# A change to a kernel

A Trainium2 kernel in raw Bass. Each change is traced through the code before it is run; then its result is given, and at the end why.

## The inputs

From the reference program:

~~~python
kernel_name = 'mk_sandwich_d2_jaxref_r8_1a3faf'
~~~

The reference program's inputs, by name, type and shape:

~~~text
L0_attn_x: float32 [1, 2048, 128]
L0_attn_WQ: float32 [128, 128]
L0_attn_WK: float32 [128, 128]
L0_attn_WV: float32 [128, 128]
L0_attn_WO: float32 [128, 128]
L0_ffn_fast_b: float32 [16, 16]
L0_ffn_w_fc: float32 [512, 128]
L0_ffn_w_proj: float32 [128, 512]
L0_ffn_u: float32 [512, 16]
L0_ffn_v: float32 [16, 128]
L0_ffn_gate: float32 []
L1_attn_W_in: float32 [512, 128]
L1_attn_conv_w: float32 [256, 1, 4]
L1_attn_conv_b: float32 [256]
L1_attn_W_x: float32 [96, 256]
L1_attn_W_dt: float32 [256, 64]
L1_attn_b_dt: float32 [256]
L1_attn_A_log: float32 [256, 16]
L1_attn_D_param: float32 [256]
L1_attn_W_out: float32 [128, 256]
L1_ffn_W: float32 [128, 128]
L1_ffn_b: float32 [128]
L1_ffn_lora_down: float32 [4, 100]
L1_ffn_lora_up: float32 [50, 4]
L1_ffn_down_aux: float32 [100, 128]
L1_ffn_up_aux: float32 [128, 50]
~~~

## The kernel

This version passes the check below. Parts that the changes do not touch are left out, as marked.

~~~python
from contextlib import ExitStack
import numpy as np
import concourse.bass as bass
from concourse import mybir
ALU = mybir.AluOpType
ACT = mybir.ActivationFunctionType
AX = mybir.AxisListType
F32 = mybir.dt.float32
BF16 = mybir.dt.bfloat16
I32 = mybir.dt.int32
P = 128
S = 2048
D = 128
HEADS, DK = 16, 8
TILES = S // P
CW = 512
CHUNKS = S // CW
TPC = CW // P
QUADS = HEADS // 4
UNITS = CHUNKS * QUADS
HIDDEN, RANK = 512, 16
HT = HIDDEN // P
DI, NST, DTR, CONV = 256, 16, 64, 4
HALVES = DI // P
LR, DDIM, UDIM = 4, 100, 50
EPS = 1e-5
MASKED = -1.0e30
LOWEST = -3.0e38
ROUND = 6
# ... lines 30 to 37 stand in the diff
    ctx = ExitStack()
    with ctx:
        def sb(name, shape, dt=F32):
# ... lines 41 to 51 stand in the diff
        xTc = [xT[:, 4 + CW * c:4 + CW * (c + 1)] for c in range(CHUNKS)]
        stats = sb("stats", [P, 2 * TILES, 6])
        moments = sb("moments", [P, NORMS * TILES, 2])
        lnvar = sb("lnvar", [P, NORMS * TILES])
        rstd = sb("rstd", [P, NORMS * TILES])
        nrm = sb("nrm", [P, 2, TPC, D])
# ... lines 58 to 69 stand in the diff
        maxparts = sb("maxparts", [P, 2, TPC, 4, 3], BF16)
        maxT = sb("maxT", [12, 2, CW], BF16)
        oT = sb("oT", [P, 2, CW])
        resid = oT
        rsum = sb("rsum", [P, 2, TPC, 4])
        attn = sb("attn", [P, 2, TPC, D])
        attnT = sb("attnT", [P, CW])
        sub = xT[:, 4:].rearrange("p (i e) -> p i e", e=D)
        xc = arena_q[:, 0:4096].rearrange("p (h t) -> p h t", h=2)
        sz = arena_q[:, 4096:8192].rearrange("p (h t) -> p h t", h=2)
        delta = arena_k[:, 0:4096].rearrange("p (h t) -> p h t", h=2)
        dxc = arena_k[:, 4096:8192].rearrange("p (h t) -> p h t", h=2)
# ... lines 82 to 91 left out
        bc_mid = flat[0:96, S + CW:S + 2 * CW]
        bc_r = flat[0:96, S + 2 * CW:S + 4 * CW].bitcast(F32)
        dtl = flat[0:DTR, S + 4 * CW:S + 8 * CW].bitcast(F32).rearrange("p (a t) -> p a t", a=2)
        sp_a, sp_b = ring[:, 0:2, :], ring[:, 2:4, :]
        carry = sb("carry", [P, HALVES, NST])
        relu = probs[:, 0, :, :]
        relu2 = probs[:, 1:3, :, :]
        ident = sb("ident", [P, P])
# ... lines 100 to 106 stand in the diff
        w_pj = probs[:, 0, 1, :]
        fb = sb("fb", [RANK, RANK])
        w_u = sb("w_u", [P, HT, RANK])
        w_v = sb("w_v", [RANK, D])
        gate = sb("gate", [P, 1])
        w_in = probs[:, 0, 2, :].rearrange("p (m e) -> p m e", m=4)
        conv_w = sb("conv_w", [P, HALVES, CONV])
        conv_b = sb("conv_b", [P, HALVES])
# ... lines 115 to 126 left out
        tern_fc = attn[:, 0, :, :]
        tern_pj = attn[:, 1, :, :].rearrange("p i e -> p (i e)")
# ... lines 129 to 160 left out
        two_ones = float(np.array([0x3F803F80], np.uint32).view(np.float32)[0])
# ... lines 162 to 167 left out
        scratch = nc.dram_tensor("split_parts", (2, 3, P, S), BF16, kind="Internal").ap()
# ... lines 169 to 172 left out
        consts = sem("consts")
# ... lines 174 to 186 left out
        stacked = [sem(f"stacked{c}") for c in range(CHUNKS)]
        pads = sem("pads")
        scores_ps, scores_max = sem("scores_ps"), sem("scores_max")
        max_parts, maxT_ps, maxT_done = sem("max_parts"), sem("maxT_ps"), sem("maxT_done")
        max_rows = [sem(f"max_rows{i}") for i in range(2)]
        sT_ps, exp_done, pv_done, pv_taken = sem("sT_ps"), sem("exp_done"), sem("pv_done"), sem("pv_taken")
        oT_ps, attn_done, attnT_ps, attnT_done = sem("oT_ps"), sem("attn_done"), sem("attnT_ps"), sem("attnT_done")
        wo_ps, sub_done = sem("wo_ps"), sem("sub_done")
        x1_done, x2_done, x3_done, x4_done = (sem(f"x{i}_done") for i in range(1, 5))
        fc_ps, relu_done, relu2_done, pj_ps = sem("fc_ps"), sem("relu_done"), sem("relu2_done"), sem("pj_ps")
        pre_ps, silu_done = sem("pre_ps"), sem("silu_done")
        dtl_ps, dtl_done, bc_ps, bcs_done = sem("dtl_ps"), sem("dtl_done"), sem("bc_ps"), sem("bcs_done")
        dt_ps, sp_a_done, sp_exp, sp_ln, delta_done, dxc_done = (sem(n) for n in ("dt_ps", "sp_a_done", "sp_exp", "sp_ln", "delta_done", "dxc_done"))
        bt_ps, diag_done, bm_ps, bnd_b_done, bnd_abs, bnd_exp, bnd_done = (sem(n) for n in ("bt_ps", "diag_done", "bm_ps", "bnd_b_done", "bnd_abs", "bnd_exp", "bnd_done"))
        over_done, over_ps, flag_done = sem("over_done"), sem("over_ps"), sem("flag_done")
        b_ps, c_ps, c_done, decay_done, bu_done, h_done, hc_done, hc_used = (
            sem(n) for n in ("b_ps", "c_ps", "c_done", "decay_done", "bu_done", "h_done", "hc_done", "hc_used"))
        y_done, yout_ps, fin_ps, stored = (sem(n) for n in ("y_done", "yout_ps", "fin_ps", "stored"))
# ... lines 205 to 218 stand in the diff
            i, _, g = pieces[v][p]
            return CW if g < unit[v][0] else P * (i + 1)
        def deal_pieces():
# ... lines 222 to 228 stand in the diff
                    room.append(room[-1] + queries(c, j) + STEP_COST)
            due = {max(step_base[v] - LEAD, 1): piece_base[v + 1] - piece_base[FIRST] for v in range(FIRST, UNITS)}
            at, done = [], 0
            for s in range(STEPS):
                rate = max([(work[n] - work[done]) / (room[t] - room[s]) for t, n in due.items() if t > s] + [0])
                upto = done
                while upto < len(order) and (work[upto + 1] + work[upto]) / 2 - work[done] < rate * (room[s + 1] - room[s]):
                    upto += 1
                upto = max([upto] + [n for t, n in due.items() if t == s + 1])
                at.append(order[done:upto])
                done = upto
            return at
# ... lines 241 to 253 stand in the diff
        EARLY = [LAST_PIECE + 5, LAST_PIECE + 9]
        def in_round(k, lag):
            return 0 <= k - lag < CHUNKS
        Y_LAG, STATS5, NORM5, NORM6, STATS7, NORM7 = 5, 12, 15, 18, 29, 31
        YOUT_AT, RSTD5_AT, RSTD6_AT, XT3_AT, TAKE3_AT, FIN_AT, RSTD7_AT = 4, 7, 8, 9, 12, 12, 15
        block = ctx.enter_context(nc.Block())
        @block.sync
        def _(sp):
            xr = a["L0_attn_x"][0].rearrange("(i p) e -> p i e", p=P)
            for c in range(CHUNKS):
                sp.dma_start(x[:, TPC * c:TPC * (c + 1), :], xr[:, TPC * c:TPC * (c + 1), :]).then_inc(x_in[c], 16)
                if c == 0:
                    for n, w in enumerate(("WQ", "WK", "WV", "WO")):
                        sp.dma_start(w_qkvo[:, n, :], a[f"L0_attn_{w}"]).then_inc(wqkv_in, 16)
            d = lambda dst, src, **k: sp.dma_start(dst, src, **k).then_inc(weights_in, 16)
# ... lines 269 to 282 left out
            d(w_out[:], a["L1_attn_W_out"])
            d(w_l[:], a["L1_ffn_W"])
            d(b_l[0:1, :], a["L1_ffn_b"].rearrange("(a o) -> a o", a=1))
            d(l_down[:], a["L1_ffn_lora_down"])
            d(l_up[:], a["L1_ffn_lora_up"])
            d(d_aux[:], a["L1_ffn_down_aux"])
            d(u_aux[:], a["L1_ffn_up_aux"])
            def stack_q(c):
# ... lines 291 to 303 stand in the diff
                for m in range(2):
                    sp.wait_ge(parts_done, 2 * c + m + 1)
                    sp.dma_start(scratch[m, :, :, CW * c:CW * (c + 1)].rearrange("s p t -> p s t"),
                                 parts[:, c % 2, m, :, :]).then_inc(parts_stored[c], 16)
            store_parts(0)
            sp.wait_ge(parts_stored[0], 32)
            sp.wait_ge(pads, 2)
            stack_q(0)
            store_parts(1)
            stack_k(0)
            sp.wait_ge(parts_stored[1], 32)
            stack_q(1)
            stack_k(1)
            for u, (c, quad) in enumerate(unit):
                if u in (4, 6):
                    store_parts(u // 2)
                    sp.wait_ge(parts_stored[u // 2], 32)
                    stack_k(u // 2)
                for c2 in range(2, CHUNKS):
                    if u in next(t for t in turn_at[step_base[QUADS * (c2 - 1)]:] if t)[:1]:
                        sp.wait_ge(sT_ps, 4 * step_base[QUADS * (c2 - 1)])
# ... lines 325 to 331 stand in the diff
                sp.wait_ge(x4_done, c + 1)
                sp.dma_start(outr[:, TPC * c:TPC * (c + 1), :], x[:, TPC * c:TPC * (c + 1), :]).then_inc(stored, 16)
            sp.wait_ge(stored, 16 * CHUNKS)
        @block.gpsimd
        def _(pool):
            def chained(ins, n):
                ins.then_inc(consts, 1)
                pool.wait_ge(consts, n)
            chained(nc.gpsimd.memset(ident[:], 1.0), 1)
            chained(nc.gpsimd.affine_select(out=ident[:], in_=ident[:], compare_op=ALU.is_equal, fill=0.0, base=0,
                                            pattern=[[-1, P]], channel_multiplier=1), 2)
            nc.gpsimd.memset(ones[:], 1.0).then_inc(consts, 1)
            nc.gpsimd.memset(xT[:, 0:4], 0.0).then_inc(consts, 1)
            nc.gpsimd.tensor_copy(ident_b[:], ident[:]).then_inc(consts, 1)
            nc.gpsimd.memset(mask_kq[:], 0.0).then_inc(consts, 1)
# ... lines 347 to 358 stand in the diff
                chained(nc.gpsimd.affine_select(out=pick[:], in_=pick[:], compare_op=ALU.not_equal, fill=1.0,
                                                base=-32 * g, pattern=[[-1, 2 * NST], [0, P]],
                                                channel_multiplier=1), 12 + g)
            for k in range(ROUNDS):
                if in_round(k, 0):
                    for m in range(HT):
                        pool.wait_ge(relu_done, HT * k + m + 1)
                        if k >= 2:
# ... lines 367 to 382 left out
        def _(pe):
            mm, tr = pe.matmul, pe.transpose
            def transposed_chunk(k, c, src, dst):
                for i in range(TPC):
                    ins = tr(dst[:, P * i:P * (i + 1)], src[:, c % 2, i, :], ident[:, :])
                ins.then_inc(xT_ps[k], 1)
            def qkv(c):
# ... lines 390 to 400 left out
                mm(q_bank(c, 0), w_qkvo[:, 0, :], xTc[c], start=True, stop=True).then_inc(qkv_ps, 1)
                mm(q_bank(c, 1), w_qkvo[:, 1, :], xTc[c], start=True, stop=True).then_inc(qkv_ps, 1)
                for i in range(TPC):
                    ins = mm(bank[3][:, P * i:P * (i + 1)], xTc[c][:, P * i:P * (i + 1)], w_qkvo[:, 2, :],
                             start=(i == 0), stop=(i == TPC - 1), skip_group_check=True)
                ins.then_inc(qkv_ps, 1)
            pe.wait_ge(consts, 2)
# ... lines 408 to 415 left out
            for m in range(HT):
                ins = tr(b0[0:RANK, P * m:P * (m + 1)], w_u[:, m, :], ident[:, :])
            ins.then_inc(prep_pe, 1)
            b1 = slot(1)
            tr(b1[0:RANK, 0:RANK], fb[:, :], ident[0:RANK, 0:RANK])
            tr(b1[0:DDIM, 32:32 + LR], l_down[:, :], ident[0:LR, 0:LR])
            tr(b1[0:LR, 64:64 + UDIM], l_up[:, :], ident[0:UDIM, 0:UDIM])
            tr(b1[0:UDIM, P:2 * P], u_aux[:, :], ident[:, :]).then_inc(prep_pe, 1)
            b2 = slot(2)
            for i in range(2):
                tr(b2[:, P * i:P * (i + 1)], w_in[:, 2 + i, :], ident[:, :])
            for i in range(2):
                ins = tr(b2[:, 2 * P + P * i:3 * P + P * i], w_out[:, P * i:P * (i + 1)], ident[:, :])
            ins.then_inc(prep_pe, 1)
            b3 = slot(3)
            for i in range(2):
                tr(b3[:, P * i:P * i + 96], w_x[:, P * i:P * (i + 1)], ident[0:96, 0:96])
            for i in range(2):
                ins = tr(b3[0:DTR, 2 * P + P * i:3 * P + P * i], w_dt[:, i, :], ident[:, :])
            ins.then_inc(prep_pe, 1)
            qkv(2)
            for g in range(2):
# ... lines 438 to 440 left out
                for k in range(2):
                    for hf in range(HALVES):
                        o = 2 * P * k + P * hf
                        ins = tr(b[:, o:o + P], w_tap[:, 2 * g + k, hf, :], ident[:, :])
# ... lines 445 to 448 left out
            for m in range(HT):
                ins = tr(b6[:, P * m:P * (m + 1)], tern_pj[:, P * m:P * (m + 1)], ident[:, :])
            ins.then_inc(prep_pe, 1)
            b7 = slot(7)
            mm(b7[0:RANK, 0:D], fbT[:, :], w_v[:, :], start=True, stop=True)
            mm(b7[0:LR, P:2 * P], ldT[:, :], d_aux[:, :], start=True, stop=True,
# ... lines 455 to 457 left out
            mm(b8[0:UDIM, 0:D], luT[:, :], r1[:, :], start=True, stop=True).then_inc(prep_pe, 1)
            b9 = slot(9)
            pe.wait_ge(prep_dve, 3)
            for m in range(HT):
                mm(b9[:, P * m:P * (m + 1)], tern_fc[:, m, :], ident[:, :], start=(m == 0), stop=False,
                   skip_group_check=True)
                ins = mm(b9[:, P * m:P * (m + 1)], q1[:, :], uT[:, P * m:P * (m + 1)], start=False,
                         stop=(m == HT - 1), skip_group_check=True)
            ins.then_inc(prep_pe, 1)
            b10 = slot(10)
            pe.wait_ge(prep_act, 9)
            mm(b10[:, 0:D], w_l[:, :], ident[:, :], start=True, stop=False)
            mm(b10[:, 0:D], r2[:, :], uaT[:, :], start=False, stop=True).then_inc(prep_pe, 1)
            pe.wait_ge(xT_done[0], CHUNKS)
            pe.wait_ge(parts_done, 2 * CHUNKS)
            pe.wait_ge(v_taken, CHUNKS)
# ... lines 474 to 503 stand in the diff
                q0 = max(0, P * (j - TPC * c))
                cut = q0 + (CW - q0 + 1) // 2
                lo, hi = (q0, cut) if part == 0 else (cut, CW)
                if part == 0:
                    if j == 0 and u:
                        pe.wait_ge(pv_taken, u)
                    pe.wait_ge(exp_done, 4 * (s + 1))
                for n in range(4):
                    ins = mm(pv_ps[32 * n:32 * n + 32, lo:hi], vaug[:, j, 4 * quad + n, :],
                             probs[:, s % 3, n, lo:hi], start=(j == 0 and part == 0),
                             stop=(j == steps[u] - 1 and part == 1), tile_position=(0, 32 * n),
# ... lines 515 to 548 stand in the diff
                for p in range(len(pieces[u])):
# ... lines 550 to 581 stand in the diff
                if c >= 3:
                    pe.wait_ge(xT_done[2], c - 2)
                transposed_chunk(1, c, xn, bank[0])
                pe.wait_ge(xT_done[1], c + 1)
                for m in range(HT):
                    if HT * c + m >= 2:
                        pe.wait_ge(relu_done, HT * c + m - 1)
                    mm(bank[1 + m % 2], fcT[:, P * m:P * (m + 1)], xTc[c], start=True, stop=True).then_inc(fc_ps, 1)
            def down(c):
# ... lines 591 to 593 left out
                for i in range(TPC):
                    for m in range(HT):
                        ins = mm(bank[3][:, P * i:P * (i + 1)], relu2[:, c % 2, m, P * i:P * (i + 1)], pjT[:, m, :],
                                 start=(i == 0 and m == 0), stop=(m == HT - 1), skip_group_check=True)
                ins.then_inc(pj_ps, 1)
            def in_projection(c):
                pe.wait_ge(xT_done[2], c + 1)
                t0 = 4 + CW * c - (CONV - 1)
                for hf in range(HALVES):
                    if c:
                        pe.wait_ge(sp_a_done, 2 * (c - 1) + hf + 1)
                    for k in range(CONV):
                        ins = mm(bank[4 + hf], tapT[:, k, P * hf:P * (hf + 1)], xT[:, t0 + k:t0 + k + CW],
# ... lines 607 to 611 left out
                for hf in range(HALVES):
                    mm(bank[6 + hf], zT[:, P * hf:P * (hf + 1)], xTc[c], start=True, stop=True).then_inc(pre_ps, 1)
            def mamba_transpose(c):
                pe.wait_ge(xn_done[2], c + 1)
                pe.wait_ge(xT_done[1], min(c + 3, CHUNKS))
                transposed_chunk(2, c, attn, bank[0])
            def x_projection(c):
                pe.wait_ge(silu_done, 4 * c + 3)
                for hf in range(HALVES):
                    ins = mm(bank[6][0:DTR, :], wxT[:, hf, 0:DTR], xc[:, hf, CW * c:CW * (c + 1)],
# ... lines 622 to 624 left out
                for hf in range(HALVES):
                    ins = mm(bank[7][0:96, :], wbcT[:, hf, :], xc[:, hf, CW * c:CW * (c + 1)],
# ... lines 627 to 629 left out
                for hf in range(HALVES):
                    mm(bank[4 + hf], wdtT[:, P * hf:P * (hf + 1)], dtl[:, c % 2, :], start=True,
                       stop=True).then_inc(dt_ps, 1)
                for i in range(TPC):
                    for hf in range(HALVES):
                        t1 = CW * c + P * i
                        ins = mm(bank[6][:, NST * i:NST * (i + 1)], xc[:, hf, t1:t1 + P], wxT[:, hf, DTR:DTR + NST],
                                 start=(i == 0 and hf == 0), stop=(hf == HALVES - 1), skip_group_check=True)
                ins.then_inc(bt_ps, 1)
            def spread_bmax(c):
                pe.wait_ge(diag_done, c + 1)
                for i in range(TPC):
                    ins = mm(bank[6][:, P * i:P * (i + 1)], ones[:, :], diag[:, i, :], start=(i == 0),
                             stop=(i == TPC - 1), skip_group_check=True)
                ins.then_inc(bm_ps, 1)
            for k in range(ROUNDS):
                if in_round(k, 0):
# ... lines 647 to 653 stand in the diff
                if in_round(k, 1):
                    down(k - 1)
                if in_round(k, 2):
                    mamba_transpose(k - 2)
                    in_projection(k - 2)
                    x_projection(k - 2)
            pe.wait_ge(over_done, 1)
            mm(bank[5][0:1, 0:1], over[:, :], ones[:, 0:1], start=True, stop=True).then_inc(over_ps, 1)
            pe.wait_ge(consts, 14)
# ... lines 663 to 666 left out
            def spread_b(n_):
# ... lines 668 to 670 left out
                mm(bank[2 + n_ % 2], pick[:, n, :], bcs[:, CW * c:CW * (c + 1)], start=True,
                   stop=True).then_inc(b_ps, 1)
            def spread_c(n_):
# ... lines 674 to 676 left out
                mm(bank[4 + n_ % 2], pick[:, NST + n, :], bcs[:, CW * c:CW * (c + 1)], start=True,
                   stop=True).then_inc(c_ps, 1)
            def out_projection(c):
                pe.wait_ge(y_done, 2 * (c + 1))
                for i in range(TPC):
                    t1 = CW * c + P * i
                    for hf in range(HALVES):
                        ins = mm(y_bank(c, 0)[:, P * i:P * (i + 1)], sz[:, hf, t1:t1 + P], woutT[:, hf, :],
# ... lines 685 to 689 left out
            def last_linear(c):
                pe.wait_ge(xT_done[3], c + 1)
                pe.wait_ge(x3_done, c + 1)
                for i in range(TPC):
                    mm(y_bank(c, 0)[:, P * i:P * (i + 1)], xTc[c][:, P * i:P * (i + 1)], wlT[:, :],
                       start=(i == 0), stop=False, skip_group_check=True)
                    ins = mm(y_bank(c, 0)[:, P * i:P * (i + 1)], ones[0:1, :], b_l[0:1, :],
# ... lines 697 to 701 left out
            for n_ in range(CHUNKS * NST):
                c, n = divmod(n_, NST)
                for hf in range(HALVES):
# ... lines 705 to 708 left out
                    mm(y_bank(c, hf), ident[:, :], hc_ring[m % NH], start=(n == 0),
# ... lines 710 to 722 left out
        def _(act):
# ... lines 724 to 730 left out
            def take_xT(k, c, src):
                act.wait_ge(xT_ps[k], c + 1)
                f(xTc[c], src, ACT.Copy).then_inc(xT_done[k], 1)
# ... lines 734 to 737 left out
            def take_qkv(c):
# ... lines 739 to 741 left out
                for m in range(2):
                    act.wait_ge(qkv_ps, 3 * c + m + 1)
                    f(parts[:, c % 2, m, 0, :], q_bank(c, m), ACT.Copy).then_inc(hi_done, 1)
                act.wait_ge(qkv_ps, 3 * c + 3)
                act.wait_ge(consts, 10)
                f(vaug[:, TPC * c:TPC * (c + 1), :, 0:DK],
                  bank[3].rearrange("p (i h d) -> p i h d", i=TPC, h=HEADS), ACT.Copy).then_inc(v_taken, 1)
            def middle_parts(c):
                for m in range(2):
                    act.wait_ge(resid_done, 2 * c + m + 1)
                    f(parts[:, c % 2, m, 1, :], resid[:, m, :], ACT.Copy).then_inc(mid_done, 1)
# ... lines 753 to 760 left out
            took(f(uT[:, :], prep_bank(0)[0:RANK, :], ACT.Copy))
            act.wait_ge(prep_pe, 2)
            b1 = prep_bank(1)
            f(fbT[:, :], b1[0:RANK, 0:RANK], ACT.Copy)
            f(ldT[:, :], b1[0:DDIM, 32:32 + LR], ACT.Copy)
            f(luT[:, :], b1[0:LR, 64:64 + UDIM], ACT.Copy)
            took(f(uaT[:, :], b1[0:UDIM, P:2 * P], ACT.Copy))
            act.wait_ge(prep_pe, 3)
            b2 = prep_bank(2)
            f(zT[:, :], b2[:, 0:2 * P], ACT.Copy)
            took(f(woutT[:, :, :].rearrange("p h e -> p (h e)"), b2[:, 2 * P:4 * P], ACT.Copy))
# ... lines 772 to 774 left out
            f(wxT[:, :, :], wx_ps[:, :, 0:96], ACT.Copy)
            for g in range(3):
                f(wbcT[:, :, 32 * g:32 * (g + 1)], wx_ps[:, :, DTR:96], ACT.Copy)
            took(f(wdtT[:, :], b3[0:DTR, 2 * P:4 * P], ACT.Copy))
            take_qkv(2)
            middle_parts(1)
            for g in range(2):
                act.wait_ge(prep_pe, 5 + g)
                took(f(tapT[:, 2 * g:2 * g + 2, :].rearrange("p k d -> p (k d)"), prep_bank(4 + g), ACT.Copy))
            take_qkv(3)
            act.wait_ge(prep_pe, 7)
            took(f(pjT[:, :, :].rearrange("p m e -> p (m e)"), prep_bank(6), ACT.Copy))
            act.wait_ge(prep_pe, 8)
            f(q1[:, :], prep_bank(7)[0:RANK, 0:D], ACT.Copy, scale=gate[0:RANK, 0:1])
            took(f(r1[:, :], prep_bank(7)[0:LR, P:2 * P], ACT.Copy))
            act.wait_ge(prep_pe, 9)
            took(f(r2[:, :], prep_bank(8)[0:UDIM, 0:D], ACT.Copy))
            middle_parts(2)
            middle_parts(3)
            act.wait_ge(prep_pe, 10)
            took(f(fcT[:, :], prep_bank(9), ACT.Copy))
            act.wait_ge(prep_pe, 11)
            took(f(wlT[:, :], prep_bank(10)[:, 0:D], ACT.Copy))
            def take_max(u):
# ... lines 799 to 817 stand in the diff
            for u, (c, _) in enumerate(unit):
                for j in range(steps[u]):
                    s_ = step_base[u] + j
                    q0 = max(0, P * (j - TPC * c))
                    for n in range(4):
                        act.wait_ge(sT_ps, 4 * s_ + n + 1)
                        if s_ >= 3:
# ... lines 825 to 832 stand in the diff
                        take_projection(u // QUADS - 1)
                    if s_ in EARLY:
                        for c2 in range(CHUNKS - 1):
                            ln_rstd(1 + EARLY.index(s_), c2)
            take_out(UNITS - 1)
            for k in range(ROUNDS):
                if in_round(k, 0):
                    take_xT(1, k, bank[0])
# ... lines 841 to 871 left out
                if in_round(k, 2):
# ... lines 873 to 885 left out
                    f(dtl[:, c % 2, :], bank[6][0:DTR, :], ACT.Copy).then_inc(dtl_done, 1)
# ... lines 887 to 892 left out
            for n_ in range(CHUNKS * NST):
# ... lines 894 to 897 left out
                f(c_ring[n_ % NC_RING], bank[4 + n_ % 2], ACT.Copy).then_inc(c_done, 1)
# ... lines 899 to 917 left out
        def _(dve):
# ... lines 919 to 946 left out
            def pre_norm(k, j, c):
                if c >= 2:
                    dve.wait_ge(xT_ps[j], c - 1)
                normalised(k, c, x_tile(c), attn if j == 2 else xn).then_inc(xn_done[j], 1)
            def post_norm(k, c, tile_of, done):
                chained(normalised(k, c, tile_of, nrm))
                xs = x[:, TPC * c:TPC * (c + 1), :]
                v.tensor_tensor(xs, xs, nrm[:, c % 2, :, :], ALU.add).then_inc(done, 1)
                dve.wait_ge(done, c + 1)
# ... lines 956 to 984 left out
            v.tensor_reduce(scl[:, 0, 0:HT], w_fc[:, :, :], AX.X, ALU.add, apply_absolute_value=True)
            chained(v.tensor_reduce(scl[:, 0, HT:HT + 1], w_pj[:, :], AX.X, ALU.add, apply_absolute_value=True))
# ... lines 987 to 990 left out
            def ternary(out, w, col):
# ... lines 992 to 996 left out
                chained(v.tensor_tensor(tmp_w[:, 1, 0:n], w, tmp_w[:, 0, 0:n], ALU.add))
# ... lines 998 to 1004 left out
            ins.then_inc(prep_dve, 1)
            dve.wait_ge(act_step, 1)
            chained(v.tensor_scalar(neg_a[:, :, :], neg_a[:, :, :], -1.0, None, ALU.mult))
            v.tensor_reduce(a_max[:, :], neg_a[:, :, :], AX.X, ALU.max).then_inc(prep_dve, 1)
            residual(2)
            low_parts(2)
            residual(3)
# ... lines 1012 to 1030 stand in the diff
                if w_ >= 2:
                    dve.wait_ge(maxT_ps, w_ - 1)
                chained(v.tensor_reduce(rowmax[:, b, :, :], maxcol[:, b, :, :, 0:unit[w_][0] + 1], AX.X, ALU.max))
                chained(v.tensor_scalar(maxparts[:, b, :, :, 0], rowmax[:, b, :, :], -1.0, None, ALU.mult))
                chained(v.scalar_tensor_tensor(maxres[:, b, :, :], rowmax[:, b, :, :], -1.0, maxparts[:, b, :, :, 0],
                                               ALU.mult, ALU.subtract))
                chained(v.tensor_copy(maxparts[:, b, :, :, 1], maxres[:, b, :, :]))
                v.tensor_tensor(maxparts[:, b, :, :, 2], maxres[:, b, :, :], maxparts[:, b, :, :, 1],
# ... lines 1039 to 1045 stand in the diff
                chained(v.reciprocal(rsum[:, u % 2, :, :], o[:, :, :, DK]))
                v.tensor_tensor(attn[:, c % 2, :, 32 * quad:32 * quad + 32].rearrange("p i (n d) -> p i n d", n=4),
                                o[:, :, :, 0:DK],
                                rsum[:, u % 2, :, :].rearrange("p i (n a) -> p i n a", a=1).to_broadcast([P, TPC, 4, DK]),
                                ALU.mult).then_inc(attn_done, 1)
            def attention_stats(c):
                dve.wait_ge(sub_done, c + 1)
                ln_stats(1, c, lambda i: sub[:, TPC * c + i, :])
            def attention_norm(c):
                post_norm(1, c, lambda i: sub[:, TPC * c + i, :], x1_done)
                pre_stats(2, c)
            dve.wait_ge(consts, 10)
            for u in range(FIRST):
                for p in range(len(pieces[u])):
                    piece_max(u, p)
                finish_max(u)
            for u in range(UNITS):
                for j in range(steps[u]):
                    for w_, p in pieces_at[step_base[u] + j]:
                        piece_max(w_, p)
                        if p == len(pieces[w_]) - 1:
                            finish_max(w_)
                    if j == 2 and u:
                        take_heads(u - 1)
                    if step_base[u] + j == EARLY[0]:
# ... lines 1071 to 1074 left out
                    if step_base[u] + j == EARLY[1]:
                        for c in range(2):
                            pre_norm(2, 1, c)
            take_heads(UNITS - 1)
# ... lines 1079 to 1087 left out
            def largest_b(c):
                dve.wait_ge(bt_ps, c + 1)
                chained(v.tensor_reduce(bmax[:, c, :], bank[6][:, 0:TPC * NST].rearrange("p (i n) -> p i n", i=TPC),
                                        AX.X, ALU.max, apply_absolute_value=True))
                if c:
                    dve.wait_ge(bm_ps, c)
                for i in range(TPC):
                    ins = v.tensor_scalar(diag[:, i, :], ident[:, :], bmax[:, c, i:i + 1], None, ALU.mult)
                ins.then_inc(diag_done, 1)
            def take_dt(c):
                for hf in range(HALVES):
                    dve.wait_ge(dt_ps, 2 * c + hf + 1)
                    v.tensor_scalar(sp_a[:, hf, :], bank[4 + hf], b_dt[:, hf:hf + 1], 20.0, ALU.add,
                                    ALU.min).then_inc(sp_a_done, 1)
            def take_delta(c):
                for hf in range(HALVES):
                    dve.wait_ge(sp_ln, 2 * c + hf + 1)
                    v.tensor_scalar(delta[:, hf, CW * c:CW * (c + 1)], sp_a[:, hf, :], 1e-4, 10.0, ALU.add,
# ... lines 1106 to 1116 left out
            def bound_scan(c):
# ... lines 1118 to 1122 left out
                for hf in range(HALVES):
                    ins = v.tensor_tensor_scan(bnd_b[:, hf, :], bnd_a[:, hf, :], bnd_h[:, hf, :],
                                               bnd_c[:, hf:hf + 1] if c else 0.0, ALU.mult, ALU.add)
                chained(ins)
                for hf in range(HALVES):
                    v.tensor_copy(bnd_c[:, hf:hf + 1], bnd_b[:, hf, CW - 1:CW])
                    v.reduce_max(bnd_m[:, c, hf:hf + 1], bnd_b[:, hf, :], AX.X).then_inc(bnd_done, 1)
# ... lines 1130 to 1152 left out
            chained(v.tensor_reduce(bmax[:, 0, 0:1], bnd_m[:, :, :], AX.XY, ALU.max))
# ... lines 1154 to 1178 left out
            def finish_y(c):
                t = slice(CW * c, CW * (c + 1))
                for hf in range(HALVES):
                    dve.wait_ge(hc_used, 2 * NST * (c + 1) - 1 + hf)
                    ins = v.scalar_tensor_tensor(y_a[:, hf, :], xc[:, hf, t], d_par[:, hf:hf + 1], y_bank(c, hf),
                                                 ALU.mult, ALU.add)
# ... lines 1185 to 1226 left out
            def plain_scan(m):
                v.tensor_tensor_scan(h_ring[m % NH], a_ring[m % NA], bu_ring[m // 2 % NB][:, m % 2, :], start_of(m), ALU.mult,
                                     ALU.add).then_inc(h_done, 1)
            def clipped_scan(m):
# ... lines 1231 to 1234 left out
                with dve.Fori(0, CW) as i:
                    v.scalar_tensor_tensor(h_next[:, :], dec[:, bass.ds(i, 1)], h_last[:, 0:1], bu[:, bass.ds(i, 1)],
                                           ALU.mult, ALU.add)
# ... lines 1238 to 1253 left out
def kernel(**inputs):
# ... lines 1255 to 1259 left out
    for name in _INS:
        arr = np.ascontiguousarray(inputs[name]).reshape(np.shape(inputs[name]) or (1, 1))
        arrays[f"in_{name}"] = arr
        aps[name] = nc.dram_tensor(f"in_{name}", arr.shape, mybir.dt.from_np(arr.dtype), kind="ExternalInput").ap()
    aps["out"] = nc.dram_tensor("out_x", (1, S, D), F32, kind="ExternalOutput").ap()
    build(nc, aps)
    return run(nc, [arrays], core_ids=[0]).results[0]["out_x"]
~~~

## The check

Each version is built for the chip and then run in the instruction-level simulator with its race detector on. The run must end, and the outputs must be finite and agree with the reference within bounds. A version can fail by a data race, a semaphore race, a deadlock, NaN or inf, wrong values, a read of memory that it has not written, or a refusal by the build. The simulator fills memory that was never written with NaN and refuses most reads of bytes that still belong to an earlier tile.

## Change 1, to the kernel above

~~~diff
--- before.py
+++ after.py
@@ -30,8 +30,7 @@
 SPLIT_Q = (0, 0, 1, 1, 0, 2)
 SPLIT_K = (0, 1, 0, 1, 2, 0)
 ROWS = ROUND * DK
-PAIR = 2 * ROWS
-AUG = PAIR + 3
+HALF = 64
 NORMS = 8
 H_BOUND = 19.99
 def build(nc, a):
@@ -41,11 +40,12 @@
             return ctx.enter_context(nc.sbuf_tensor(name, shape, dt))
         def sem(name):
             return ctx.enter_context(nc.semaphore(name))
-        bank = [ctx.enter_context(nc.psum_tensor(f"bank{i}", [P, CW], F32))[:, :] for i in range(8)]
+        banks = ctx.enter_context(nc.psum_tensor("bank", [P, 8, CW], F32))
+        bank = [banks[:, i, :] for i in range(8)]
         st_bank = bank[0:3]
-        qk_ps = bank[3:6]
-        pv_ps = bank[6]
-        misc = bank[7]
+        pv_ps = bank[7]
+        def slot_banks(k):
+            return banks[:, 3 + 2 * (k % 2):5 + 2 * (k % 2), :]
         x = sb("x", [P, TILES, D])
         xn = sb("xn", [P, 2, TPC, D])
         xT = sb("xT", [P, 4 + S])
@@ -58,12 +58,11 @@
         arena_q = sb("arena_q", [P, 8192])
         arena_k = sb("arena_k", [P, 8192])
         arena_v = sb("arena_v", [P, 8192])
-        qs = arena_q[:, :].bitcast(BF16).rearrange("p (b h t) -> p b h t", b=2, h=HEADS)
+        qs = arena_q[:, 0:4096].bitcast(BF16).rearrange("p (b h t) -> p b h t", b=2, h=8)
         ks = arena_k[:, :].bitcast(BF16).rearrange("p (h t) -> p h t", h=8)
         vaug = arena_v[:, :].rearrange("p (j h e) -> p j h e", j=TILES, h=HEADS)
         parts = sb("parts", [P, 2, 2, 3, CW], BF16)
         probs = sb("probs", [P, 3, 4, CW])
-        junk = sb("junk", [P, 2, CW], BF16)
         maxcol = sb("maxcol", [P, 2, TPC, 4, CHUNKS])
         rowmax = sb("rowmax", [P, 2, TPC, 4])
         maxres = sb("maxres", [P, 2, TPC, 4])
@@ -100,7 +99,7 @@
         ident_b = sb("ident_b", [P, P], BF16)
         ones = sb("ones", [P, P])
         mask_kq = sb("mask_kq", [P, P], BF16)
-        mask_qk = sb("mask_qk", [P, CW])
+        mask_qk = sb("mask_qk", [P, P], BF16)
         pick = sb("pick", [96, 2 * NST, P], BF16)
         w_qkvo = sb("w_qkvo", [P, 4, D])
         w_fc = probs[:, 0, 0, :].rearrange("p (m e) -> p m e", m=HT)
@@ -205,14 +204,14 @@
         clip_done, carry_set, y_sum, y_clip = (sem(n) for n in ("clip_done", "carry_set", "y_sum", "y_clip"))
         eps_set = sem("eps_set")
         unit = [(u // QUADS, u % QUADS) for u in range(UNITS)]
-        pieces = [[(i, n, g) for g in range(c + 1) for i in range(TPC) for n in range(4)] for c, _ in unit]
+        pieces = [[(i, m, g) for g in range(c + 1) for i in range(TPC) for m in range(2)] for c, _ in unit]
         steps = [TPC * (c + 1) for c, _ in unit]
         piece_base = [sum(len(p) for p in pieces[:u]) for u in range(UNITS + 1)]
         step_base = [sum(steps[:u]) for u in range(UNITS + 1)]
         FIRST = 2
         LEAD = 4
         STEPS = step_base[UNITS]
-        PIECE_COST, STEP_COST = 200, 1000
+        PIECE_COST, STEP_COST = 110, 1000
         def queries(c, j):
             return CW - max(0, P * (j - TPC * c))
         def piece_keys(v, p):
@@ -222,7 +221,7 @@
             order = [(v, p) for v in range(FIRST, UNITS) for p in range(len(pieces[v]))]
             work = [0]
             for v, p in order:
-                work.append(work[-1] + piece_keys(v, p) + PIECE_COST)
+                work.append(work[-1] + 2 * piece_keys(v, p) + PIECE_COST)
             room = [0]
             for c, n in zip([c for c, _ in unit], steps):
                 for j in range(n):
@@ -241,13 +240,32 @@
         pieces_at = deal_pieces()
         turn_at = [[FIRST - 1]] + [[v for v in range(FIRST, UNITS) if (v, len(pieces[v]) - 1) in pieces_at[s - 1]]
                                    for s in range(1, STEPS)]
-        misc_order = [("max", v) for v in range(FIRST - 1)]
+        def halves(s):
+            todo = pieces_at[s]
+            n = (len(todo) + 1 - s % 2) // 2
+            return todo[:n], todo[n:]
+        jobs = []
+        for u in range(FIRST):
+            jobs += [("piece", piece_base[u] + p) for p in range(len(pieces[u]))]
+            jobs += [("max", u)] * (u < FIRST - 1)
         for u in range(UNITS):
             for j in range(steps[u]):
-                misc_order += [("max", v) for v in turn_at[step_base[u] + j]]
-                misc_order += [("out", u - 1)] * (j == 2 and u > 0)
-                misc_order += [("project", u // QUADS - 1)] * (j == 3 and u > 0 and u % QUADS == 0)
-        misc_order += [("out", UNITS - 1), ("project", CHUNKS - 1)]
+                s_ = step_base[u] + j
+                for half in halves(s_):
+                    jobs += [("piece", piece_base[v] + p) for v, p in half]
+                jobs += [("max", v) for v in turn_at[s_]]
+                jobs += [("out", u - 1)] * (j == 2 and u > 0)
+                jobs += [("project", u // QUADS - 1)] * (j == 3 and u > 0 and u % QUADS == 0)
+        jobs += [("out", UNITS - 1), ("project", CHUNKS - 1)]
+        job_at = {job: k for k, job in enumerate(jobs)}
+        def job_banks(kind, n):
+            return slot_banks(job_at[kind, n])
+        LAG = 3
+        step_unit = [(u, j) for u in range(UNITS) for j in range(steps[u])]
+        weigh_at = [[] for _ in range(2 * STEPS + LAG + 2)]
+        for s_, (u, j) in enumerate(step_unit):
+            weigh_at[2 * s_ + LAG + (j == 0)].append((u, j, 0))
+            weigh_at[2 * s_ + LAG + 1].append((u, j, 1))
         ROUNDS = CHUNKS + 3
         AHEAD = 3
         LAST_PIECE = max(s for s in range(STEPS) if pieces_at[s])
@@ -291,13 +309,13 @@
                 for par in range(2):
                     for t in range(ROUND):
                         src = scratch[0, SPLIT_Q[t]].rearrange("(hp par d) t -> par d hp t", par=2, d=DK)[par]
-                        row = ROWS * par + DK * t
-                        sp.dma_start(qs[row:row + DK, c % 2, par::2, :], src[:, :, CW * c:CW * (c + 1)]).then_inc(stacked[c], 16)
+                        row = HALF * par + DK * t
+                        sp.dma_start(qs[row:row + DK, c % 2, :, :], src[:, :, CW * c:CW * (c + 1)]).then_inc(stacked[c], 16)
             def stack_k(c):
                 for par in range(2):
                     for t in range(ROUND):
                         src = scratch[1, SPLIT_K[t]].rearrange("(hp par d) t -> par d hp t", par=2, d=DK)[par]
-                        row = ROWS * par + DK * t
+                        row = HALF * par + DK * t
                         sp.dma_start(ks[row:row + DK, :, CW * c:CW * (c + 1)],
                                      src[:, :, CW * c:CW * (c + 1)]).then_inc(stacked[c], 16)
             def store_parts(c):
@@ -325,7 +343,8 @@
                         stack_q(c2)
                 sp.wait_ge(maxT_done, u + 1)
                 for n in range(4):
-                    sp.dma_start(qs[PAIR:AUG, c % 2, 4 * quad + n, :],
+                    row = HALF * (n % 2) + ROWS
+                    sp.dma_start(qs[row:row + 3, c % 2, 2 * quad + n // 2, :],
                                  maxT[3 * n:3 * n + 3, u % 2, :]).then_inc(max_rows[u % 2], 16)
             outr = a["out"][0].rearrange("(i p) e -> p i e", p=P)
             for c in range(CHUNKS):
@@ -347,12 +366,13 @@
             chained(nc.gpsimd.memset(mask_qk[:], 0.0), 7)
             nc.gpsimd.affine_select(out=mask_kq[:], in_=mask_kq[:], compare_op=ALU.is_ge, fill=MASKED, base=0,
                                     pattern=[[1, P]], channel_multiplier=-1).then_inc(consts, 1)
-            nc.gpsimd.affine_select(out=mask_qk[:, CW - P:], in_=mask_qk[:, CW - P:], compare_op=ALU.is_ge,
-                                    fill=MASKED, base=0, pattern=[[-1, P]], channel_multiplier=1).then_inc(consts, 1)
+            nc.gpsimd.affine_select(out=mask_qk[:], in_=mask_qk[:], compare_op=ALU.is_ge, fill=MASKED, base=0,
+                                    pattern=[[-1, P]], channel_multiplier=1).then_inc(consts, 1)
             nc.gpsimd.memset(vaug[:, :, :, DK:], 1.0).then_inc(consts, 1)
-            nc.gpsimd.memset(arena_q[:, :], 0.0).then_inc(pads, 1)
+            pool.wait_ge(consts, 10)
+            nc.gpsimd.memset(arena_k[32:64, :], two_ones).then_inc(pads, 1)
             pool.wait_ge(pads, 1)
-            nc.gpsimd.memset(arena_k[PAIR:P, :], two_ones).then_inc(pads, 1)
+            nc.gpsimd.memset(arena_k[96:P, :], two_ones).then_inc(pads, 1)
             pool.wait_ge(pads, 2)
             chained(nc.gpsimd.memset(pick[:], 0.0), 11)
             for g in range(3):
@@ -474,30 +494,54 @@
             pe.wait_ge(prep_act, PREP_SLOTS)
             pe.wait_ge(consts, 10)
             pe.wait_ge(pads, 2)
+            def slot_free(kind, n):
+                k = job_at[kind, n]
+                if k >= 2:
+                    kind, n = jobs[k - 2]
+                    if kind == "piece":
+                        pe.wait_ge(scores_max, n + 1)
+                    elif kind == "max":
+                        pe.wait_ge(maxT_done, n + 1)
+                    elif kind == "out":
+                        pe.wait_ge(attn_done, n + 1)
+                    else:
+                        pe.wait_ge(sub_done, n + 1)
             def scores(v, p):
                 c, quad = unit[v]
-                i, n, g = pieces[v][p]
-                h, gp = 4 * quad + n, piece_base[v] + p
+                i, m, g = pieces[v][p]
+                gp = piece_base[v] + p
                 if p == 0 and quad == 0:
                     pe.wait_ge(stacked[c], 16 * 4 * ROUND)
-                if gp >= 3:
-                    pe.wait_ge(scores_max, gp - 2)
-                w = CW if g < c else P * (i + 1)
-                mm(qk_ps[gp % 3][:, 0:w], qs[0:PAIR, c % 2, h, P * i:P * (i + 1)],
-                   ks[0:PAIR, h // 2, CW * g:CW * g + w], start=True, stop=True).then_inc(scores_ps, 1)
-            def scores_T(u, j, n):
+                slot_free("piece", gp)
+                b = job_banks("piece", gp)
+                on_diag = g == c
+                w = P * (i + 1) if on_diag else CW
+                for par in range(2):
+                    r = HALF * par
+                    ins = mm(b[:, par, 0:w], qs[r:r + ROWS, c % 2, 2 * quad + m, P * i:P * (i + 1)],
+                             ks[r:r + ROWS, 2 * quad + m, CW * g:CW * g + w], start=True, stop=not on_diag)
+                if on_diag:
+                    for par in range(2):
+                        ins = mm(b[:, par, w - P:w], ident_b[:, :], mask_qk[:, :], start=False, stop=True)
+                ins.then_inc(scores_ps, 1)
+            def scores_T(u, j, m):
                 c, quad = unit[u]
-                g = 4 * (step_base[u] + j) + n
-                if g >= 3:
-                    pe.wait_ge(exp_done, g - 2)
                 q0 = CW - queries(c, j)
-                h = 4 * quad + n
                 on_diag = j >= TPC * c
-                ins = mm(st_bank[g % 3][:, q0:CW], ks[0:AUG, h // 2, P * j:P * (j + 1)],
-                         qs[0:AUG, c % 2, h, q0:CW], start=True, stop=not on_diag)
+                for par in range(2):
+                    g = 4 * (step_base[u] + j) + 2 * m + par
+                    if g >= 3:
+                        pe.wait_ge(exp_done, g - 2)
+                    r = HALF * par
+                    ins = mm(st_bank[g % 3][:, q0:CW], ks[r:r + ROWS + 3, 2 * quad + m, P * j:P * (j + 1)],
+                             qs[r:r + ROWS + 3, c % 2, 2 * quad + m, q0:CW], start=True, stop=not on_diag)
+                    if not on_diag:
+                        ins.then_inc(sT_ps, 1)
                 if on_diag:
-                    ins = mm(st_bank[g % 3][:, q0:q0 + P], ident_b[:, :], mask_kq[:, :], start=False, stop=True)
-                ins.then_inc(sT_ps, 1)
+                    for par in range(2):
+                        g = 4 * (step_base[u] + j) + 2 * m + par
+                        mm(st_bank[g % 3][:, q0:q0 + P], ident_b[:, :], mask_kq[:, :], start=False,
+                           stop=True).then_inc(sT_ps, 1)
             def weigh(u, j, part):
                 c, quad = unit[u]
                 s = step_base[u] + j
@@ -515,34 +559,31 @@
                              skip_group_check=True)
                 if part == 1:
                     ins.then_inc(pv_done, 1)
-            def misc_free(job):
-                k = misc_order.index(job)
-                if k:
-                    kind, n = misc_order[k - 1]
-                    pe.wait_ge({"max": maxT_done, "out": attn_done, "project": sub_done}[kind], n + 1)
             def turn_max(v):
                 pe.wait_ge(max_parts, v + 1)
-                misc_free(("max", v))
-                m16 = misc.bitcast(BF16)
+                slot_free("max", v)
+                m16 = job_banks("max", v)[:, 0, :].bitcast(BF16)
                 for i in range(TPC):
                     ins = tr(m16[0:12, P * i:P * (i + 1)], maxparts[:, v % 2, i, :, :].rearrange("p n s -> p (n s)"),
                              ident_b[:, :])
                 ins.then_inc(maxT_ps, 1)
             def turn_out(u):
                 pe.wait_ge(pv_taken, u + 1)
-                misc_free(("out", u))
-                for i in range(TPC):
-                    ins = tr(misc[:, P * i:P * (i + 1)], oT[:, u % 2, P * i:P * (i + 1)], ident[:, :])
+                slot_free("out", u)
+                b = job_banks("out", u)
+                for i in range(TPC):
+                    ins = tr(b[:, 0, P * i:P * (i + 1)], oT[:, u % 2, P * i:P * (i + 1)], ident[:, :])
                 ins.then_inc(oT_ps, 1)
             def project_out(c):
                 pe.wait_ge(attn_done, QUADS * (c + 1))
-                misc_free(("project", c))
-                for i in range(TPC):
-                    ins = tr(misc[:, P * i:P * (i + 1)], attn[:, c % 2, i, :], ident[:, :])
+                slot_free("project", c)
+                b = job_banks("project", c)
+                for i in range(TPC):
+                    ins = tr(b[:, 0, P * i:P * (i + 1)], attn[:, c % 2, i, :], ident[:, :])
                 ins.then_inc(attnT_ps, 1)
                 pe.wait_ge(attnT_done, c + 1)
                 for i in range(TPC):
-                    ins = mm(misc[:, P * i:P * (i + 1)], attnT[:, P * i:P * (i + 1)], w_qkvo[:, 3, :],
+                    ins = mm(b[:, 1, P * i:P * (i + 1)], attnT[:, P * i:P * (i + 1)], w_qkvo[:, 3, :],
                              start=(i == 0), stop=(i == TPC - 1), skip_group_check=True)
                 ins.then_inc(wo_ps, 1)
             for u in range(FIRST):
@@ -550,32 +591,25 @@
                     scores(u, p)
                 if u < FIRST - 1:
                     turn_max(u)
-            last = None
             for u in range(UNITS):
                 pe.wait_ge(max_rows[u % 2], 64 * (u // 2 + 1))
                 for j in range(steps[u]):
                     s_ = step_base[u] + j
-                    todo = pieces_at[s_]
-                    ends, done = (1, 2, 4, 5, 6, 8), 0
-                    for k, end in enumerate(ends):
-                        if k in (2, 5):
-                            if last is not None:
-                                weigh(*last, k // 3)
-                        else:
-                            scores_T(u, j, k if k < 2 else k - 1)
-                        upto = (len(todo) * end + 4) // 8
-                        for v, p in todo[done:upto]:
+                    for m, half in enumerate(halves(s_)):
+                        scores_T(u, j, m)
+                        for v, p in half:
                             scores(v, p)
-                        done = upto
-                    last = (u, j)
+                        for part in weigh_at[2 * s_ + m]:
+                            weigh(*part)
                     for v in turn_at[s_]:
                         turn_max(v)
                     if j == 2 and u:
                         turn_out(u - 1)
                     if j == 3 and u and u % QUADS == 0:
                         project_out(u // QUADS - 1)
-            weigh(*last, 0)
-            weigh(*last, 1)
+            for parts_left in weigh_at[2 * STEPS:]:
+                for part in parts_left:
+                    weigh(*part)
             turn_out(UNITS - 1)
             def up(c):
                 pe.wait_ge(xn_done[1], c + 1)
@@ -647,7 +681,7 @@
                     up(k)
                 if k == 0:
                     project_out(CHUNKS - 1)
-                if k == 2:
+                if k == 1:
                     pe.wait_ge(sub_done, CHUNKS)
                 if in_round(k, 3):
                     spread_bmax(k - 3)
@@ -799,19 +833,21 @@
                 act.wait_ge(maxT_ps, u + 1)
                 if u >= 2:
                     act.wait_ge(max_rows[u % 2], 64 * (u // 2))
-                f(maxT[:, u % 2, :], misc.bitcast(BF16)[0:12, 0:CW], ACT.Copy).then_inc(maxT_done, 1)
+                f(maxT[:, u % 2, :], job_banks("max", u)[:, 0, :].bitcast(BF16)[0:12, 0:CW],
+                  ACT.Copy).then_inc(maxT_done, 1)
             def take_out(u):
                 act.wait_ge(pv_done, step_base[u + 1])
                 if u >= 2:
                     act.wait_ge(oT_ps, u - 1)
                 f(oT[:, u % 2, :], pv_ps, ACT.Copy).then_inc(pv_taken, 1)
             def take_projection(c):
+                b = job_banks("project", c)
                 act.wait_ge(attnT_ps, c + 1)
                 if c:
                     act.wait_ge(wo_ps, c)
-                f(attnT[:, :], misc, ACT.Copy).then_inc(attnT_done, 1)
+                f(attnT[:, :], b[:, 0, :], ACT.Copy).then_inc(attnT_done, 1)
                 act.wait_ge(wo_ps, c + 1)
-                f(sub[:, TPC * c:TPC * (c + 1), :].rearrange("p i e -> p (i e)"), misc,
+                f(sub[:, TPC * c:TPC * (c + 1), :].rearrange("p i e -> p (i e)"), b[:, 1, :],
                   ACT.Copy).then_inc(sub_done, 1)
             for u in range(FIRST - 1):
                 take_max(u)
@@ -825,8 +861,8 @@
                             act.wait_ge(pv_done, s_ - 2)
                         f(probs[:, s_ % 3, n, q0:CW], st_bank[(4 * s_ + n) % 3][:, q0:CW],
                           ACT.Exp, scale=DK ** -0.5).then_inc(exp_done, 1)
-                    if j == 0 and u:
-                        take_out(u - 1)
+                        if n == 1 and j == 1 and u:
+                            take_out(u - 1)
                     for v in turn_at[s_]:
                         take_max(v)
                     if j == 3 and u and u % QUADS == 0:
@@ -1012,19 +1048,12 @@
             low_parts(3)
             def piece_max(w_, p):
                 c, _ = unit[w_]
-                i, n, g = pieces[w_][p]
+                i, m, g = pieces[w_][p]
                 gp = piece_base[w_] + p
+                w = CW if g < c else P * (i + 1)
                 dve.wait_ge(scores_ps, gp + 1)
-                if gp >= 2:
-                    dve.wait_ge(scores_max, gp - 1)
-                out = maxcol[:, w_ % 2, i, n, g:g + 1]
-                src = qk_ps[gp % 3]
-                if g < c:
-                    v.reduce_max(out, src, AX.X).then_inc(scores_max, 1)
-                else:
-                    w = P * (i + 1)
-                    v.tensor_tensor_reduce(junk[:, gp % 2, 0:w], src[:, 0:w], mask_qk[:, CW - w:CW], 1.0, LOWEST,
-                                           ALU.add, ALU.max, out).then_inc(scores_max, 1)
+                v.tensor_reduce(maxcol[:, w_ % 2, i, 2 * m:2 * m + 2, g], job_banks("piece", gp)[:, :, 0:w], AX.X,
+                                ALU.max).then_inc(scores_max, 1)
             def finish_max(w_):
                 b = w_ % 2
                 dve.wait_ge(scores_max, piece_base[w_ + 1])
@@ -1039,7 +1068,7 @@
                                 ALU.subtract).then_inc(max_parts, 1)
             def take_heads(u):
                 c, quad = unit[u]
-                o = misc.rearrange("p (i n e) -> p i n e", i=TPC, n=4)
+                o = job_banks("out", u)[:, 0, :].rearrange("p (i n e) -> p i n e", i=TPC, n=4)
                 dve.wait_ge(oT_ps, u + 1)
                 if c >= 2:
                     dve.wait_ge(attnT_ps, c - 1)
~~~

### Trace

1. Hunks in order.
 - Constants: `HALF = 64` replaces `PAIR`/`AUG`; `ROWS` is 48.
 - PSUM: one `banks` tensor [P, 8, CW]; scores_T keeps banks 0-2, slots are banks 3-4 and 5-6, `pv_ps` moves to 7.
 - SBUF: `qs` halves to 8 head pairs, `junk` goes, `mask_qk` becomes bf16 [P, P].
 - Scheduling: pieces cover two heads; `jobs`, `halves`, `weigh_at`.
 - SP: new rows in stacking and the max-row DMA.
 - Pool: memsets of `arena_k` 32:64 and 96:128; the `arena_q` memset goes.
 - PE: `slot_free`, paired `scores` and `scores_T`, job banks, step loop, `k == 1` wait.
 - ACT: job banks; `take_out` at j = 1 after n = 1.
 - DVE: one two-bank `tensor_reduce` per piece.

2. Layout. Head 4·quad+2m+par sits at pair 2·quad+m, rows 64·par to 64·par+47. The stack writes `qs[row:row + DK, c % 2, :, :]` with row = 64·par + 8t, so rows 0-47 and 64-111. `qs` needs 2·8·512 bf16 = 4096 fp32 columns, equal to `arena_q[:, 0:4096]`. Max rows go to 64·(n%2)+48, pair 2·quad+n//2: the same head. `stacked[c]` counts 24 DMAs of 16, and PE waits 16·4·6 = 384.

3. Are rows 48-50 and 112-114 written before `scores_T` reads 51 rows? In `ks`, Pool writes ones to 32:64 and 96:128, and the stack then overwrites 32-47 and 96-111. SP has `sp.wait_ge(pads, 2)` before `stack_q(0)`, so the ones cannot land late. In `qs` the rows come from `maxT`, behind `max_rows` 64·(u//2+1). `scores` reads only `r:r + ROWS`. The dropped zero fill had kept the other head of a pair out of a 96-row contraction; with 48 rows per head it has no reader left.

4. Operand legality. Start partitions 0 and 64 are row positions the Trainium skill's tensor-engine page admits, with 48 or 51 rows inside 64. Its PSUM page warns that different row tiles must not write one bank at once: par 0 and par 1 write `b[:, 0]` and `b[:, 1]`, or st banks g%3 and (g+1)%3. The mask matmuls span all rows and re-enter both banks, but each shares the rows of the earlier matmul in its bank, and matmuls start and complete in order on that queue. Each stays within 512 columns.

5. Mask. `mask_qk` keeps 0 where p − j ≥ 0, so row is query and column is key. `ident_b` as stationary reproduces it, added at `w - P:w`, the diagonal block for w = 128(i+1). The first matmul starts each bank, so `start=False` adds. -1e30 is finite in bf16. Values hold.

6. `scores_T` on the diagonal: can par 1 wait on something unsignalled? For g it waits exp_done g−2, meaning exps through g−3. For s = 0, m = 1, par 1: g = 3 needs exp 0, signalled by the m = 0 masks. In general g−3 belongs to the previous pair. Increments of `sT_ps` stay in n order.

7. Slots. Job k uses slot k%2 and waits for the consumer of job k−2: `scores_max`, `maxT_done`, `attn_done` or `sub_done`, each at n+1. PE order equals `jobs`: pieces of unit 0, max 0, pieces of unit 1, then per step two halves, max, out, project. DVE handles pieces in the same global order. After max 0, the second following job waits `maxT_done` 1, which ACT gives in its prelude `take_max`. Out at j = 2 is read by `take_heads` at DVE's j = 2, after that step's pieces. Project needs `attn_done` from the step before. No reversed pair appears.

8. `weigh_at`. Step s, j ≠ 0: part 0 at index 2s+3 (step s+1, m = 1), part 1 at 2s+4 (step s+2, m = 0). For j = 0 both are at 2s+4 in order. Exp of step s needs pv_done s−2, hence weigh of s−3, issued in step s−1. The last indices are 2·STEPS+1 and +2, inside the list of 2·STEPS+5 and drained by the `parts_left` loop.

9. Does `take_out` close a cycle? Let B = step_base[u]. The last weigh of u−1 is issued at step B+1, m = 0. ACT waits for it after exp n = 1 of B+1, whose scores PE issued earlier in that half. PE next needs `pv_taken` u at step B+2, m = 0; its intervening waits reach only exps before n = 2 until B+2 par 1, which follows `take_out`. The final `take_out(15)` follows all exps, and PE drains first. This loop advances.

10. Does the new dealing start unit 8 before its queries can be stacked? SP stacks chunk 2 only after sT_ps 4·16, at the first turn from step 16 on. Unit work is 6000, 15072, 24144, 33216 for c = 0 to 3. From step 0 the steepest rate is 27072/15840 = 1.71, ending unit 4 at step 12. From there 69360/45312 = 1.53 binds; unit 5 ends near step 18 and unit 8 begins near step 33. From step 44 the rate is 1.52: unit 9 turns near 55, unit 12 begins near 76. Both starts follow their required steps 16 and 48, and SP's DMAs at u = 5 and u = 9 precede them.

11. DVE piece. Input [P, 2, w] is one PSUM operand; output is maxcol's two heads at g, shape [P, 2]. The removed `scores_max` wait guarded `junk`, now gone. `finish_max` still waits for `piece_base[w_ + 1]`, and its reduce over groups 0..c finds all written.

12. Handover. `project_out(3)` runs in round 0, in banks 5-6, and the wait for its `sub_done` now stands at `k == 1`; `down(0)` in round 1 uses bank 3, last used by out 15, whose reader `project_out(3)` has already waited for through `attn_done`. ACT signals `sub_done` right after `wo_ps`, so nothing from round 1 feeds it. Banks 4-7 are first used in round 2, after `attn_done`, `sub_done` and `pv_taken`. At entry the waits on `xT_done`, `parts_done`, `v_taken` and `prep_act` free every bank. ACT's last `take_projection` is in omitted lines, but PE already blocks on its `attnT_done`.

13. Pool: the tenth increment of `consts` is the vaug memset, so `pool.wait_ge(consts, 10)` is reachable. Memsets start at 32 and 96 with 32 partitions each.

14. No fault follows. The riskiest access is the diagonal pair sharing a slot with the job two back, closed by `slot_free` and the in-order mask matmuls. Remaining doubt is builder treatment of two open groups in one PSUM tensor and of omitted uses of removed names. The forecast is a pass.

Verdict before the run: it passes the check (chance of passing: 84 in 100).

### Result

The version passed the check. It also gave the right result on a Trainium2 chip.

## Why change 1 passed

A near version failed with a data race:

~~~text
RaceCondition: Serialization hazard (Pool instruction with Q7 core 2 writing SBUF partitions 32-47 then Pool instruction with Q7 core 0 writing SBUF partitions 32-47): the earlier instruction is Pool instruction #15 and engine Pool is only synchronized with Pool instructions through #12 when the current instruction issues; two Q7 cores both reading, or both writing, the same 16 SBUF partitions at the same time can corrupt data and hang the Pool engine (seen on trn2 hardware). Make the Pool engine wait for the earlier instruction's completion before it issues the current one.
Earlier instruction:
[cut]
~~~

From that version to this one:

~~~diff
--- before.py
+++ after.py
@@ -370,4 +370,5 @@
                                     pattern=[[-1, P]], channel_multiplier=1).then_inc(consts, 1)
             nc.gpsimd.memset(vaug[:, :, :, DK:], 1.0).then_inc(consts, 1)
+            pool.wait_ge(consts, 10)
             nc.gpsimd.memset(arena_k[32:64, :], two_ones).then_inc(pads, 1)
             pool.wait_ge(pads, 1)
~~~

The easiest place to break was Pool's padding writes. `memset(vaug[:, :, :, DK:], 1.0)` starts at partition 0, so core 2 writes partitions 32-47. `memset(arena_k[32:64, :], two_ones)` starts at 32, so core 0 writes 32-47. The buffers differ, but the partitions are shared.

The rule comes from the message: two Q7 cores must not write the same 16 partitions at once. The Trainium skill's GPSIMD page adds that consecutive Pool instructions are no barrier between cores.

`pool.wait_ge(consts, 10)` closes it. The vaug memset carries the tenth `consts` increment, so every earlier full-height write has completed. The near version differs only by this line. There Pool had last waited inside `chained(..., 7)`; the two `affine_select` calls and the vaug memset follow. That matches the message's #12 and #15, so #15 is likely the vaug memset and the current one the 32:64 memset.

The kernel before had `memset(arena_q[:, :], 0.0)` there, which starts at partition 0 like its predecessor and so keeps the same core map. Its `pool.wait_ge(pads, 1)` then stood before the memset starting at 96. The new pair keeps `pads` waits after each memset.

The trace in hindsight. The forecast was right. Step 13 came nearest, but it treated the new wait only as "reachable" and the memsets only by start and height. It never asked which cores share partitions 32-47, so the wait's purpose went unseen. Steps 7 to 9 carried the deadlock question; their counts hold: last weighing indices 2·STEPS+1 and +2 in a list of 2·STEPS+5. Step 10's 6000 and 15072, and its rates 1.71 and 1.53, also recount. The pass settles step 14's doubts about two open groups and omitted uses of removed names. Step 12 rested on left-out ACT lines for the last `take_projection`.

To carry over. When a Pool memset is moved to a new start partition, map its Q7 cores from that start and check that Pool waits for, or drains after, every earlier Pool instruction in which a different core writes the same 16 partitions, even in another buffer.
